# A change to a kernel

A Trainium2 kernel in raw Bass. Each change is traced through the code before it is run; then its result is given, and at the end why.

## The inputs

From the reference program:

~~~python
kernel_name = 'mk_adaln_attn_ffn_d1_seqx_r8_3b5f33'
~~~

The reference program's inputs, by name, type and shape:

~~~text
x: float32 [32, 128, 128]
cond_512: float32 [32, 64]
L0_cond_weight: float32 [128, 128]
L0_cond_bias: float32 [128]
L0_cond_affine_w: float32 [128, 64]
L0_cond_affine_b: float32 [128]
L0_attn_Wq: float32 [128, 1024]
L0_attn_Wk: float32 [128, 256]
L0_attn_Wv: float32 [128, 256]
L0_attn_Wpost: float32 [1024, 128]
L0_cond2_k_aff_w: float32 [128, 64]
L0_cond2_k_aff_b: float32 [128]
L0_cond2_k_w: float32 [128, 128]
L0_cond2_k_b: float32 [128]
L0_cond2_o_aff_w: float32 [128, 64]
L0_cond2_o_aff_b: float32 [128]
L0_cond2_o_w: float32 [128, 128]
L0_cond2_o_b: float32 [128]
L0_ffn_gate_w: float32 [8, 128]
L0_ffn_W1: float32 [8, 128, 128]
L0_ffn_b1: float32 [8, 128]
L0_ffn_W2: float32 [8, 128, 128]
L0_ffn_b2: float32 [8, 128]
~~~

## The kernel

This version passes the check below. Parts that the changes do not touch are left out, as marked.

~~~python
from contextlib import ExitStack
import numpy as np
import concourse.bass as bass
from concourse import mybir
F32 = mybir.dt.float32
BF16 = mybir.dt.bfloat16
I32 = mybir.dt.int32
ALU = mybir.AluOpType
ACT = mybir.ActivationFunctionType
AX = mybir.AxisListType
P = 128
BATCH = 32
# ... lines 13 to 18 left out
MH, MD = 16, 8
SHIFTS = MH // 2 + 1
# ... lines 21 to 29 left out
EARLY, RECENT = range(BATCH - 2 * QUAD), range(BATCH - 2 * QUAD, BATCH)
LOOP_FROM, LOOP_TO = 4, BATCH - 2
def build(nc, xT, condT, aff_wT, aff_b, mod_wT, mod_b, wq, wk, wv, wpost, gate_wT,
          w1, b1T, w2, b2, out):
    ctx = ExitStack()
    with ctx:
# ... lines 36 to 46 left out
        ones = sb("ones", [P, P])
# ... lines 48 to 90 left out
        pair = sb("pair", [P, SHIFTS, P])
        score = sb("score", [P, MH, 2 * MH])
        h_max = sb("h_max", [P, MH])
        shifted = sb("shifted", [P, MH, MH])
        weight = sb("weight", [P, 2, MH, MH])
        h_den = sb("h_den", [P, MH])
        h_rden = sb("h_rden", [P, MH])
        mix_lo = sb("mix_lo", [P, MH // 2, P])
        mix_part = sb("mix_part", [P, P])
        mix_hi = sb("mix_hi", [P, 2, MH // 2, P])
# ... lines 101 to 142 left out
        def key_out(b):
            return misc[1][:, 0:1, :] if s_is(b, BATCH - 1) else bank_x[1][:, 0:1, :]
        def mix_out(b):
            return bank_d[:, 0, :] if isinstance(b, int) and b >= BATCH - 3 else misc[1][:, 0, :]
        s_ld_mod, s_ld_modw, s_ld_x0, s_ld_x, s_ld_qkv = (sem("ld_mod"), sem("ld_modw"), sem("ld_x0"),
                                                         sem("ld_x"), sem("ld_qkv"))
        s_ld_post, s_ld_ffn = sem("ld_post"), sem("ld_ffn")
# ... lines 150 to 161 left out
        s_post_mm, s_x1T, s_x1s, s_kx_mm, s_kxT = sem("post_mm"), sem("x1T"), sem("x1s"), sem("kx_mm"), sem("kxT")
        s_kxn_mm, s_kx2, s_x1n_mm, s_x1n = sem("kxn_mm"), sem("kx2"), sem("x1n_mm"), sem("x1n")
        s_pair, s_score, s_twice, s_mirror = sem("pair"), sem("score"), sem("twice"), sem("mirror")
# ... lines 165 to 179 left out
        HALF = QUADS // 2
# ... lines 181 to 184 left out
        def unit(u):
            return (u // (QUADS - 1), u % (QUADS - 1)) if u < AHEAD * (QUADS - 1) else (u - AHEAD * (QUADS - 1), QUADS - 1)
        def n(b):
            return b + 1
        def need(eng, s, v):
            if not (isinstance(v, int) and v <= 0):
                eng.wait_ge(s, v)
        def has(b):
            return not isinstance(b, int) or 0 <= b < BATCH
# ... lines 194 to 201 left out
        def s_is(s, number):
            return isinstance(s, int) and s == number
        def late(s):
            return isinstance(s, int) and s > BATCH
        def col(b):
            return bass.ds(b * P, P)
        block = ctx.enter_context(nc.Block())
        @block.vector
        def _(dve):
            V = nc.vector
            V.memset(ones[:, :], 1.0).then_inc(s_zero, 1)
# ... lines 213 to 222 left out
            V.tensor_tensor(modw_sq[:, :, :], modw_sb[:, :, :], modw_sb[:, :, :], ALU.mult).then_inc(s_sq, 1)
            dve.wait_ge(s_style, 3)
            V.tensor_tensor(style_sq[:, :, :], style[:, :, :], style[:, :, :], ALU.mult).then_inc(s_sq, 1)
# ... lines 226 to 231 left out
            V.tensor_tensor(newton[:, :, :], inv_root[:, :, :], inv_root[:, :, :], ALU.mult).then_inc(s_demod, 1)
            dve.wait_ge(s_demod, 2)
            V.tensor_tensor(newton[:, :, :], newton[:, :, :], power[:, :, :], ALU.mult).then_inc(s_demod, 1)
            dve.wait_ge(s_demod, 3)
            V.tensor_scalar(newton[:, :, :], newton[:, :, :], -0.5, 1.5, ALU.mult, ALU.add).then_inc(s_demod, 1)
            dve.wait_ge(s_demod, 4)
            V.tensor_tensor(demod[:, :, :], newton[:, :, :], inv_root[:, :, :], ALU.mult).then_inc(s_demod, 1)
            dve.wait_ge(s_zero, 4)
            dve.wait_ge(s_owned, 3)
            def heads_max(s, i):
                p, first_w = i // 2, i % 2 * 2
                dve.wait_ge(s_s_mm, 4 * s + i + 1)
                need(dve, s_neg_mm, n(s - 1))
                V.tensor_reduce(bass.AP(row_max, first_w * (P + 1) + HPG * p, [[HPG * P, P], [P + 1, 2], [KEY, 2], [1, 1]]),
                                bank_s[:, :, :].rearrange("p (w h) t -> p w h t", h=2), AX.X, ALU.max).then_inc(s_max, 1)
            def normalise(s, part):
                dve.wait_ge(s_av_mm, 2 * s + part + 1)
                dve.wait_ge(s_rden, n(s))
                need(dve, s_post_mm, s)
                V.tensor_tensor(attT[:, HPG * part:HPG * (part + 1), :],
                                bank_a[part][:, :].rearrange("p (w q) -> p w q", q=P), inv_den[:, :, :],
                                ALU.mult).then_inc(s_attT, 1)
# ... lines 254 to 265 left out
            def first_choice(tiles):
                lg, rs, cd, fi = (part(t, tiles) for t in (logits, rest, cand, first))
                top, key_ = part(r_max, tiles), part(r_key, tiles)
                step(V.tensor_reduce(top, lg, AX.X, ALU.max))
                ROUTE_STEPS["exp", tiles[0]] = step(V.tensor_tensor(rs, lg, over_e(top), ALU.subtract))
                step(V.scalar_tensor_tensor(out=cd, in0=rs, scalar=0.0, in1=over_t(rank8, tiles),
                                            op0=ALU.is_equal, op1=ALU.mult))
                step(V.tensor_reduce(key_, cd, AX.X, ALU.max))
                step(V.tensor_tensor(fi, over_t(rank8, tiles), over_e(key_), ALU.is_equal))
            def second_choice(tiles, exps):
                rs, cd, fi, ch, gt = (part(t, tiles) for t in (rest, cand, first, chosen, gates))
                top, key_ = part(r_max, tiles), part(r_key, tiles)
                dve.wait_ge(s_rt_exp, exps)
                step(V.scalar_tensor_tensor(out=rs, in0=fi, scalar=-2.0, in1=gt, op0=ALU.mult, op1=ALU.add))
                step(V.tensor_reduce(top, rs, AX.X, ALU.max))
                step(V.tensor_tensor(cd, rs, over_e(top), ALU.is_equal))
                step(V.tensor_tensor(cd, cd, over_t(rank8, tiles), ALU.mult))
# ... lines 283 to 286 left out
            def ranked(into):
# ... lines 288 to 292 left out
                step(V.tensor_tensor(t88[:, :, :], t88[:, :, :], index8[:, :].unsqueeze(1).to_broadcast(wide), ALU.mult))
                step(V.tensor_reduce(order_f[:, :], t88[:, :, :], AX.X, ALU.add))
                return step(V.tensor_copy(into[:, :], order_f[:, :]))
            def count_ahead():
                dve.wait_ge(s_log_mm, 4)
                dve.wait_ge(s_const, 3)
                top, fi = part(r_max, EARLY), part(first, EARLY)
                lg = misc[0][:, :, :].rearrange("p w f -> p (w f)")[:, 0:len(EARLY) * EXPERTS].rearrange(
                    "p (t e) -> p t e", e=EXPERTS)
                step(V.tensor_reduce(top, lg, AX.X, ALU.max))
                ROUTE_STEPS["tops"] = step(V.tensor_tensor(fi, lg, over_e(top), ALU.is_ge))
                ROUTE_STEPS["count1"] = step(V.tensor_reduce(count[:, :], fi.rearrange("p t e -> p e t"), AX.X, ALU.add))
            def pick_ahead():
                dve.wait_ge(s_cnt1_mm, 1)
                step(V.scalar_tensor_tensor(out=key[:, :], in0=bank_s[:, 0, 0:EXPERTS], scalar=float(EXPERTS),
                                            in1=index8[:, :], op0=ALU.mult, op1=ALU.add))
                ROUTE_STEPS["pick"] = ranked(ahead_order)
                step(V.tensor_scalar(not_ahead[:, :], place[:, :], float(AHEAD), None, ALU.is_ge))
            def slot(s, j):
                a, c, h, d = s + 1, s - 1, s - 2, s - 3
                A, B, C, H, D = has(a), has(s), has(c), has(h), has(d)
                ja, jc, jh, jd = 1 - j, 1 - j, j, 1 - j
                def mixed(low):
                    if D:
                        dve.wait_ge(s_lo, 4 * d + 4)
                        dve.wait_ge(s_hi, 4 * d + 4)
                        V.tensor_tensor(mix_sum[:, :], low, mix_hi[:, jd, 0, :], ALU.add).then_inc(s_msum, 1)
                        dve.wait_ge(s_hrden, n(d))
                        dve.wait_ge(s_msum, n(d))
                        need(dve, s_mixT_mm, n(d - 1))
                        V.tensor_tensor(mix[:, :].rearrange("p (h e) -> p h e", e=MD),
                                        mix_sum[:, :].rearrange("p (h e) -> p h e", e=MD),
                                        h_rden[:, :].unsqueeze(2).to_broadcast([P, MH, MD]), ALU.mult).then_inc(s_mix, 1)
                def head_scores():
                    if H:
                        dve.wait_ge(s_pair, n(h))
                        need(dve, s_shifted, n(h - 1))
                        V.tensor_reduce(score[:, 0:SHIFTS, 0:MH], pair[:, :, :].rearrange("p r (h e) -> p r h e", e=MD),
                                        AX.X, ALU.add).then_inc(s_score, 1)
                def head_shift():
                    if H:
                        dve.wait_ge(s_mirror, n(h))
                        V.tensor_reduce(h_max[:, :], score[:, :, 0:MH].rearrange("p r h -> p h r"), AX.X,
                                        ALU.max).then_inc(s_hmax, 1)
                    if H:
                        dve.wait_ge(s_hmax, n(h))
                        need(dve, s_weight, n(h - 1))
                        V.tensor_tensor(shifted[:, :, :], score[:, :, 0:MH],
                                        h_max[:, :].unsqueeze(1).to_broadcast([P, MH, MH]),
                                        ALU.subtract).then_inc(s_shifted, 1)
                def own_copies():
                    if H:
                        dve.wait_ge(s_score, n(h))
                        V.tensor_reduce(score[:, 1:MH // 2, MH:2 * MH], score[:, 1:MH // 2, 0:MH].unsqueeze(3), AX.X,
                                        ALU.max).then_inc(s_twice, 1)
                        dve.wait_ge(s_twice, n(h))
                        top = MH // 2 - 1
                        V.tensor_reduce(score[:, SHIFTS:MH, 0:MH],
                                        bass.AP(score, top * (2 * MH - 1) + MH,
                                                [[2 * MH * MH, P], [-(2 * MH - 1), top], [1, MH], [1, 1]]),
                                        AX.X, ALU.max).then_inc(s_mirror, 1)
                def weight_sums():
                    dve.wait_ge(s_weight, n(d))
                    need(dve, s_mix, n(d - 1))
                    V.tensor_reduce(h_den[:, :], weight[:, jd, :, :].rearrange("p r h -> p h r"), AX.X,
                                    ALU.add).then_inc(s_hden, 1)
                def weight_inverses():
                    dve.wait_ge(s_hden, n(d))
                    V.reciprocal(h_rden[:, :], h_den[:, :]).then_inc(s_hrden, 1)
                def weighted_rows():
                    dve.wait_ge(s_weight, n(d))
                    need(dve, s_mix, n(d - 1))
                    V.tensor_tensor(mix_lo[:, :, :].rearrange("p r (h e) -> p r h e", e=MD),
                                    weight[:, jd, 0:MH // 2, :].unsqueeze(3).to_broadcast([P, MH // 2, MH, MD]),
                                    bass.AP(kx2, jd * 2 * P, [[4 * P, P], [MD, MH // 2], [MD, MH], [1, MD]]),
                                    ALU.mult).then_inc(s_lo, 1)
                def row_sum():
                    dve.wait_ge(s_lo, 4 * d + 1)
                    V.tensor_reduce(mix_part[:, :], mix_lo[:, :, :].rearrange("p r f -> p f r"), AX.X,
                                    ALU.add).then_inc(s_lo, 3)
                def attended():
                    dve.wait_ge(s_post_mm, n(c))
# ... lines 375 to 410 stand in the diff
                        weight_sums()
                        weight_inverses()
                        pick_ahead()
                    if C:
                        attended()
                    head_scores()
                    own_copies()
                    head_shift()
                    if D:
                        if s > BATCH:
                            weight_sums()
                            weight_inverses()
                        weighted_rows()
                        row_sum()
                        mixed(mix_part[:, :])
                    if s == BATCH + 2:
                        dve.wait_ge(s_log, 1)
                        dve.wait_ge(s_const, 3)
                        first_choice(EARLY)
                if not isinstance(s, int) or s < BATCH:
                    loop_slot()
                else:
                    drain_slot()
            slots(dve, slot)
            dve.wait_ge(s_log, 2)
            first_choice(RECENT)
            second_choice(range(BATCH), 2)
            ROUTE_STEPS["count"] = step(V.tensor_reduce(count[:, :], chosen[:, :, :].rearrange("p t e -> p e t"),
                                                        AX.X, ALU.add))
# ... lines 440 to 442 left out
            step(V.tensor_tensor(keep_loop[:, :], keep[:, :], not_ahead[:, :], ALU.mult))
            step(V.scalar_tensor_tensor(out=key[:, :], in0=keep_loop[:, :], scalar=-float(EXPERTS), in1=index8[:, :],
                                        op0=ALU.mult, op1=ALU.add))
# ... lines 446 to 450 left out
            step(V.tensor_tensor(gates[:, :, :], gates[:, :, :], over_e(r_max[:, :]), ALU.mult))
            step(V.tensor_tensor(gates[:, :, :], gates[:, :, :], chosen[:, :, :], ALU.mult))
            ROUTE_STEPS["gates"] = step(V.tensor_tensor(gates[:, :, :], gates[:, :, :], over_t(keep), ALU.mult))
            ROUTE_STEPS["loop"] = step(V.tensor_tensor(loop_gates[:, :, :], gates[:, :, :], over_t(not_ahead), ALU.mult))
# ... lines 455 to 461 left out
            def add_expert(k, q):
                dve.wait_ge(s_gate_now, k + 1)
                dve.wait_ge(s_e_mm, k * QUADS + q + 1)
                for t in range(QUAD):
                    tile = q * QUAD + t
                    V.scalar_tensor_tensor(out=acc_all[:, tile, :], in0=bank_e[q % 2][:, t, :],
                                           scalar=gate_run[:, k, tile:tile + 1], in1=acc_all[:, tile, :],
                                           op0=ALU.mult, op1=ALU.add).then_inc(s_e, 1)
# ... lines 470 to 479 left out
            with dve.Fori(2, runs) as k:
                with dve.Fori(0, QUADS // 2) as two:
                    q = two * 2
                    for i in range(2):
# ... lines 484 to 486 left out
                        for t in range(QUAD):
                            tile = (q + i) * QUAD + t
                            row = acc_all[:, bass.ds(tile, 1), :].rearrange("p a f -> p (a f)")
                            gate = gate_run[:, :, :].rearrange("p k t -> p (k t)")[:, bass.ds(k * BATCH + tile, 1)]
                            V.scalar_tensor_tensor(out=row, in0=bank_e[i][:, t, :], scalar=gate, in1=row,
                                                   op0=ALU.mult, op1=ALU.add).then_inc(s_e, 1)
        @block.sync
        def _(sp):
# ... lines 495 to 505 left out
            sp.dma_start(wpost_sb[:, :, :], wpost.rearrange("(c k) n -> k c n", k=P)).then_inc(s_ld_post, 16)
            sp.dma_start(gate_sb[:, :], gate_wT).then_inc(s_ld_post, 16)
# ... lines 508 to 521 left out
        def _(pe):
            mm = nc.tensor.matmul
            def keep_going(count):
                for _ in range(count):
                    mm(bank_a[1][:, 0:P], ones[:, :], ones[:, :], start=True, stop=True, skip_group_check=True)
# ... lines 527 to 545 left out
            def scores(s, j, g):
                need(pe, s_max, 4 * s + g)
                if g == 0:
                    need(pe, s_neg, s)
                pe.wait_ge(s_q16, 2 * s + g // 2 + 1)
                for w in range(2):
                    last = mm(bank_s[:, 2 * w:2 * w + 2, :], q16[:, j, g // 2, g % 2 * 2 + w, :], k16[:, j, g // 2, :, :],
                              start=(w == 0), stop=True, skip_group_check=True)
                last.then_inc(s_s_mm, 1)
# ... lines 555 to 568 left out
            def denominators(s):
                pe.wait_ge(s_prob, 4 * n(s))
                for g in range(GROUPS):
                    rows = slice(32 * g, 32 * (g + 1))
                    last = mm(bank_d[rows, :, :], ones[:, 0:32], prob[:, g, :, :], start=True, stop=True,
                              skip_group_check=True)
                last.then_inc(s_den_mm, 1)
# ... lines 576 to 587 left out
            def posts(b, part):
                pe.wait_ge(s_attT, 2 * b + part + 1)
                for k in range(4 * part, 4 * part + 4):
                    last = mm(bank_d[:, 0, :], wpost_sb[:, k, :], attT[:, k, :],
                              start=(k == 0), stop=(k == CHUNKS - 1))
                if part == 1:
                    last.then_inc(s_post_mm, 1)
            parts_early = [EARLY[a:b] for a, b in ((0, 6), (6, 13), (13, 19), (19, 24))]
            def gate_logits(tiles):
                pe.wait_ge(s_tok, tiles[-1] + 1)
                if tiles[0] == EARLY[0]:
                    pe.wait_ge(s_k, BATCH)
                    pe.wait_ge(s_v, BATCH)
                    pe.wait_ge(s_k16, 2 * BATCH)
                if tiles[0] == RECENT[0]:
                    pe.wait_ge(s_log, 1)
                for b in tiles:
                    last = mm(misc[0][:, :, :].rearrange("p w f -> p (w f)")[:, b * EXPERTS:(b + 1) * EXPERTS],
                              tok_all[:, col(b)], gate_sb[:, :], start=(b in (EARLY[0], RECENT[0])), stop=True,
                              skip_group_check=True)
                last.then_inc(s_log_mm, 1)
            def x1_transpose(quads):
                pe.wait_ge(s_x1T, BATCH)
# ... lines 611 to 621 left out
            def ahead_hidden(u):
                x, q = unit(u)
# ... lines 624 to 629 left out
            def ahead_output(u):
                x, q = unit(u)
                pe.wait_ge(s_ah, u + 1)
                need(pe, s_ao, u - 1)
                for t in range(QUAD):
                    last = mm(bank_a[u % 2][:, t * P:(t + 1) * P], hT[:, u % 2, t * P:(t + 1) * P],
                              w2_sb[:, bass.ds(picked[x], 1), :].rearrange("p a f -> p (a f)"),
                              start=(t == 0), stop=True, skip_group_check=True)
                last.then_inc(s_ao_mm, 1)
            def ahead(*units):
                for u in units:
                    ahead_output(u)
                    if u + 2 < UNITS:
                        ahead_hidden(u + 2)
            def slot(s, j):
                a, c, h, d = s + 1, s - 1, s - 2, s - 3
                A, B, C, H, D = has(a), has(s), has(c), has(h), has(d)
                ja = 1 - j
                final = s_is(s, BATCH - 1)
                def keys(b):
                    pe.wait_ge(s_x1s, n(b))
                    mm(key_out(b)[:, 0, :], modw_sb[:, 1, :], x1s[:, :], start=True, stop=True).then_inc(s_kx_mm, 1)
                def keys_turned(b):
                    pe.wait_ge(s_kxT, n(b))
                    nc.tensor.transpose(key_out(b)[:, 0, :], kxT[:, :], ident[:, :]).then_inc(s_kxn_mm, 1)
                def mixing_turned(b):
                    need(pe, s_tok, b)
                    pe.wait_ge(s_mix, n(b))
                    nc.tensor.transpose(mix_out(b), mix[:, :], ident[:, :]).then_inc(s_mixT_mm, 1)
                def tokens_made(b):
                    pe.wait_ge(s_mixT, n(b))
                    mm(mix_out(b), modw_sb[:, 2, :], mixT[:, :], start=True, stop=True).then_inc(s_o_mm, 1)
                def loop_slot():
                    if s_is(s, -1):
                        keep_going(8)
                    if final:
                        gate_logits(parts_early[0])
                    if A:
# ... lines 668 to 682 stand in the diff
                        scores_t(s, j, 0)
                    if A:
                        pe.wait_ge(s_q, 2 * a + 1)
                        for i in range(2):
                            mm(misc[0][:, i, :], wk_sb[:, i * P:(i + 1) * P], yT[:, :],
# ... lines 688 to 697 stand in the diff
                        keep_going(6)
# ... lines 699 to 706 stand in the diff
                        need(pe, s_q, 2 * a)
# ... lines 708 to 721 stand in the diff
                        if A:
                            pe.wait_ge(s_v, n(a))
# ... lines 724 to 735 stand in the diff
                    if D:
                        if A:
                            pe.wait_ge(s_q, 2 * n(a))
                        mixing_turned(d)
# ... lines 740 to 754 stand in the diff
                        pick()
                        pe.wait_ge(s_ld_ffn, 16 * (3 + P // EXPERTS))
                        ahead_hidden(0)
                        pe.wait_ge(s_tok, d)
                        keys(c)
                        ahead_hidden(1)
                        keys_turned(c)
                        pe.wait_ge(s_x1T, n(c))
                        ahead(0, 1, 2)
                        mixing_turned(d)
                        ahead(3)
                        tokens_made(d)
                    if s == BATCH + 1:
                        ahead(4, 5, 6)
                        mixing_turned(d)
                        ahead(7)
                        tokens_made(d)
                    if s == BATCH + 2:
                        ahead(8)
                        gate_logits(RECENT[:-1])
                        mixing_turned(d)
                        ahead_output(9)
                        tokens_made(d)
                        ahead_hidden(11)
                        gate_logits(RECENT[-1:])
                        ahead(10, 11)
                if isinstance(s, int) and s >= BATCH:
                    drain_slot()
                else:
# ... lines 784 to 787 left out
            mm(misc[0][:, 0, 0:EXPERTS], ones[:, :], count[:, :], start=True, stop=True).then_inc(s_cnt_mm, 1)
# ... lines 789 to 797 left out
            def hidden(q, i):
                mm(bank_t[i][:, :, :], w1_now[:, :], tok_all[:, bass.ds(q * QUAD * P, QUAD * P)],
                   start=True, stop=True).then_inc(s_h_mm, 1)
            def output(k, q, i):
# ... lines 802 to 804 left out
                for t in range(QUAD):
                    last = mm(bank_e[i][:, t, :], hT[:, i, t * P:(t + 1) * P],
                              w2_run[:, bass.ds(k, 1), :].rearrange("p a f -> p (a f)"),
# ... lines 808 to 846 left out
        def _(act):
            def f(out_, in_, func=ACT.Copy, **kw):
                return nc.scalar.activation(out_, in_, func, **kw)
            act.wait_ge(s_zero, 1)
            f(act_warm[:, :], ones[:, 0:1], ACT.Sqrt).then_inc(s_warm, 1)
# ... lines 852 to 867 left out
            def copy_q(b, j, half):
                act.wait_ge(s_q_mm, 2 * b + half + 1)
                need(act, s_t_mm, 4 * n(b - 2))
                need(act, s_q16, n(b - 2))
                f(qT[:, j, half, :, :], misc[half][:, :, :]).then_inc(s_q, 1)
            def invert_den(s):
                act.wait_ge(s_den_mm, n(s))
                need(act, s_rden, s)
                f(log_den[:, :, :], bank_d[:, :, :], ACT.Ln).then_inc(s_ln, 1)
                act.wait_ge(s_ln, n(s))
                need(act, s_attT, 2 * s)
                f(inv_den[:, :, :], log_den[:, :, :], ACT.Exp, scale=-1.0).then_inc(s_rden, 1)
# ... lines 880 to 893 left out
            def narrow_q(b, j, half):
                act.wait_ge(s_q, 2 * b + half + 1)
                need(act, s_s_mm, 4 * n(b - 2))
                f(q16[:, j, half, :, :], qT[:, j, half, :, :]).then_inc(s_q16, 1)
            picked = []
            def take_expert(x):
                picked.append(act.value_load(ahead_order[0:1, x:x + 1], min_val=0, max_val=EXPERTS - 1))
                f(ahead_w1[:, x, :], w1_sb[:, bass.ds(picked[x], 1), :].rearrange("p a f -> p (a f)")).then_inc(s_ah_w1, 1)
            def ahead_relu(u):
                x, q = unit(u)
                act.wait_ge(s_ah_mm, u + 1)
                need(act, s_ao_mm, u - 1)
                f(hT[:, u % 2, :], bank_t[u % 2][:, :, :].rearrange("p t f -> p (t f)"), ACT.Relu,
                  bias=b1_sb[:, bass.ds(picked[x], 1)]).then_inc(s_ah, 1)
            def ahead_keep(u):
                x, q = unit(u)
                act.wait_ge(s_ao_mm, u + 1)
                f(ahead_out[:, x, q * QUAD:(q + 1) * QUAD, :].rearrange("p t f -> p (t f)"),
                  bank_a[u % 2][:, :]).then_inc(s_ao, 1)
            def ahead(*units):
                for u in units:
                    ahead_keep(u)
                    if u + 2 < UNITS:
                        ahead_relu(u + 2)
            def slot(s, j):
                a, c, h, d = s + 1, s - 1, s - 2, s - 3
                A, B, C, H, D = has(a), has(s), has(c), has(h), has(d)
                ja, jc, jh, jd = 1 - j, 1 - j, j, 1 - j
                def head_weights():
                    if H:
                        act.wait_ge(s_shifted, n(h))
# ... lines 925 to 939 stand in the diff
                    act.wait_ge(s_demod, 5)
                    f(x1s[:, :], x_all[:, col(c)], scale=style[:, 1, bass.ds(c, 1)]).then_inc(s_x1s, 1)
                def keys_out():
                    act.wait_ge(s_kx_mm, n(c))
                    need(act, s_kxn_mm, n(c - 1))
                    act.wait_ge(s_demod, 5)
                    f(kxT[:, :], key_out(c)[:, 0, :], ACT.Identity, scale=demod[:, 1, bass.ds(c, 1)],
                      bias=modb_sb[:, 1:2]).then_inc(s_kxT, 1)
                def keys_twice():
                    act.wait_ge(s_kxn_mm, n(c))
                    need(act, s_lo, 4 * n(c - 2))
# ... lines 951 to 968 stand in the diff
                        take_expert(0)
                        x1_scaled()
                        take_expert(1)
                        ahead_relu(0)
                        keys_out()
                        ahead_relu(1)
# ... lines 975 to 995 stand in the diff
                        route_exp(RECENT)
                        ahead(10, 11)
# ... lines 998 to 1010 stand in the diff
                if A:
                    act.wait_ge(s_kv_mm, n(a))
                    need(act, s_t_mm, 4 * n(a - 2))
                    f(kT[:, ja, :, :], misc[0][:, 0:2, :]).then_inc(s_k, 1)
                    need(act, s_s_mm, 4 * n(a - 2))
# ... lines 1016 to 1050 stand in the diff
            def set_gate(k, e):
                f(gate_run[:, bass.ds(k, 1), :].rearrange("p a t -> p (a t)"),
                  loop_gates[:, :, bass.ds(e, 1)].rearrange("p t a -> p (t a)")).then_inc(s_gate_now, 1)
            def set_expert(k, e):
                f(w2_run[:, bass.ds(k, 1), :], w2_sb[:, bass.ds(e, 1), :]).then_inc(s_w2_now, 1)
            def set_hidden(e):
                f(b1_now[:, :], b1_sb[:, bass.ds(e, 1)]).then_inc(s_b1, 1)
                f(w1_now[:, :], w1_sb[:, bass.ds(e, 1), :].rearrange("p a f -> p (a f)")).then_inc(s_w1, 1)
            def relu(count, i):
                act.wait_ge(s_h_mm, count)
                f(hT[:, i, :], bank_t[i][:, :, :].rearrange("p t f -> p (t f)"), ACT.Relu,
                  bias=b1_now[:, :]).then_inc(s_h, 1)
            act.wait_ge(s_rt, ROUTE_STEPS["n"])
            e = act.value_load(order[0:1, 0:1], min_val=0, max_val=EXPERTS - 1)
            set_hidden(e)
            set_expert(0, e)
            runs = act.value_load(n_run[0:1, 0:1], min_val=3, max_val=EXPERTS - 1)
            act.wait_ge(s_b1, 1)
            for i in range(2):
                relu(i + 1, i)
            copy_x1(range(HALF, QUADS))
            act.wait_ge(s_rt, ROUTE_STEPS["loop"])
            set_gate(0, e)
            act.wait_ge(s_gT_mm, 1)
            f(gatesT[:, :, :], misc[1][:, 0:2, :]).then_inc(s_gT, 1)
            for x in range(AHEAD):
                f(ahead_gate[:, x, :], gates[:, :, bass.ds(picked[x], 1)].rearrange("p t a -> p (t a)")).then_inc(s_ah_gate, 1)
            def next_expert(k):
                e = act.value_load(order[0:1, bass.ds(k + 1, 1)], min_val=0, max_val=EXPERTS - 1)
                set_expert(k + 1, e)
# ... lines 1081 to 1109 left out
        def _(pool):
            G = nc.gpsimd
            G.memset(ident[:, :], 0.0).then_inc(s_blank, 1)
            G.memset(own_head[:, :, :, :], 0.0).then_inc(s_blank, 1)
            pool.wait_ge(s_blank, 2)
            G.affine_select(out=ident[:, :], in_=ident[:, :], compare_op=ALU.not_equal, fill=1.0, base=0,
                            pattern=[[-1, P]], channel_multiplier=1).then_inc(s_const, 1)
            G.affine_select(out=own_head[:, :, :, :], in_=own_head[:, :, :, :], compare_op=ALU.not_equal, fill=1.0,
                            base=0, pattern=[[-HPG, PAIRS], [-KEY, 2], [-1, HPG]],
                            channel_multiplier=1).then_inc(s_const, 1)
            pool.wait_ge(s_const, 2)
            pool.wait_ge(s_style, 3)
            def slot(s, j):
                a, c, h, d = s + 1, s - 1, s - 2, s - 3
                A, B, C, H, D = has(a), has(s), has(c), has(h), has(d)
                ja, jc, jh, jd = 1 - j, 1 - j, j, 1 - j
                def xs_of(b, jb):
                    need(pool, s_y_mm, n(b - 2))
                    pool.wait_ge(s_style, 3)
                    G.tensor_tensor(xs[:, jb, :], x_all[:, col(b)],
                                    style[:, 0, bass.ds(b, 1)].to_broadcast([P, P]), ALU.mult).then_inc(s_xs, 1)
                if isinstance(s, int) and s == -2:
                    pool.wait_ge(s_ld_x0, 16)
                if isinstance(s, int) and s + 2 == QUAD:
                    pool.wait_ge(s_ld_x, 32)
                if A:
                    pool.wait_ge(s_yT, n(a))
                if has(s + 2):
                    xs_of(s + 2, j)
                if A:
                    G.tensor_tensor(x_all[:, col(a)], x_all[:, col(a)], yT[:, :], ALU.add).then_inc(s_xy, 1)
                if D:
                    pool.wait_ge(s_weight, n(d))
                    need(pool, s_msum, n(d - 2))
                    G.tensor_tensor(mix_hi[:, jd, :, :].rearrange("p r (h e) -> p r h e", e=MD),
                                    weight[:, jd, MH // 2:MH, :].unsqueeze(3).to_broadcast([P, MH // 2, MH, MD]),
                                    bass.AP(kx2, jd * 2 * P + MD * MH // 2,
                                            [[4 * P, P], [MD, MH // 2], [MD, MH], [1, MD]]),
                                    ALU.mult).then_inc(s_hi, 1)
                    for i, r in enumerate((4, 2, 1)):
# ... lines 1150 to 1155 stand in the diff
                    G.tensor_tensor(pair[:, :, :],
                                    bass.AP(kx2, jc * 2 * P, [[4 * P, P], [0, SHIFTS], [1, P]]),
                                    bass.AP(kx2, jc * 2 * P, [[4 * P, P], [MD, SHIFTS], [1, P]]),
                                    ALU.mult).then_inc(s_pair, 1)
                if isinstance(s, int) and s == 0:
                    for e in range(EXPERTS):
                        G.memset(index8[:, e:e + 1], float(e))
                        last = G.memset(rank8[:, e:e + 1], float(EXPERTS - e))
                    last.then_inc(s_const, 1)
                    pool.wait_ge(s_const, 3)
            slots(pool, slot)
            pool.wait_ge(s_ah_gate, AHEAD)
            pool.wait_ge(s_ao, UNITS)
            for q in range(QUADS):
                quad = slice(q * QUAD, (q + 1) * QUAD)
                own = q < HALF
                if own:
                    G.tensor_tensor(ahead_out[:, 1, quad, :], ahead_out[:, 1, quad, :],
                                    ahead_gate[:, 1, quad].unsqueeze(2).to_broadcast([P, QUAD, P]),
                                    ALU.mult).then_inc(s_pool_step, 1)
                    pool.wait_ge(s_pool_step, 2 * q + 1)
                pool.wait_ge(s_scaled, scaled_by(q))
                G.tensor_tensor(ahead_out[:, 0, quad, :], ahead_out[:, 0, quad, :], ahead_out[:, 1, quad, :],
                                ALU.add).then_inc(s_pool_step, 1)
                pool.wait_ge(s_pool_step, 2 * q + 2 if own else HALF + q + 1)
                pool.wait_ge(s_b2, q + 1)
                pool.wait_ge(s_e, (2 if own else 2 + QUADS) * QUAD + QUAD * (q + 1))
                G.tensor_tensor(acc_all[:, quad, :], acc_all[:, quad, :], ahead_out[:, 0, quad, :],
                                ALU.add).then_inc(s_added, 1)
_INS = ("xT", "condT", "aff_wT", "aff_b", "mod_wT", "mod_b", "wq", "wk", "wv", "wpost", "gate_wT",
# ... lines 1186 to 1214 left out
~~~

## The check

Each version is built for the chip and then run in the instruction-level simulator with its race detector on. The run must end, and the outputs must be finite and agree with the reference within bounds. A version can fail by a data race, a semaphore race, a deadlock, NaN or inf, wrong values, a read of memory that it has not written, or a refusal by the build. The simulator fills memory that was never written with NaN and refuses most reads of bytes that still belong to an earlier tile.

## Change 1, to the kernel above

~~~diff
--- before.py
+++ after.py
@@ -375,36 +375,38 @@
                     dve.wait_ge(s_xy, n(c))
                     V.tensor_tensor(x_all[:, col(c)], bank_d[:, 0, :], x_all[:, col(c)], ALU.add).then_inc(s_x1T, 1)
                 def loop_slot():
+                    if B:
+                        heads_max(s, 3)
+                    if C:
+                        normalise(c, 1)
                     if D:
                         weight_sums()
                         weighted_rows()
-                    head_scores()
                     if C:
                         attended()
+                    head_scores()
+                    if D:
+                        row_sum()
                     if A:
                         heads_max(a, 0)
                     if D:
-                        row_sum()
+                        weight_inverses()
+                    mixed(mix_part[:, :])
                     if A:
                         heads_max(a, 1)
-                    if D:
-                        weight_inverses()
-                    mixed(mix_part[:, :])
                     head_shift()
-                    if A:
-                        heads_max(a, 2)
-                    if s_is(s, BATCH - 1):
-                        count_ahead()
-                    if B:
-                        normalise(s, 0)
                     if has(a + 1):
                         dve.wait_ge(s_y_raw, n(a + 1))
                         need(dve, s_kv_mm, n(a))
                         need(dve, s_xy, n(a))
                         V.tensor_scalar(yT[:, :], misc[0][:, 1, :], CLAMP, -CLAMP, ALU.min, ALU.max).then_inc(s_yT, 1)
+                    if s_is(s, BATCH - 1):
+                        count_ahead()
+                    if B:
+                        normalise(s, 0)
                     if A:
-                        heads_max(a, 3)
-                    if B:
+                        heads_max(a, 2)
+                    if s_is(s, BATCH - 1):
                         normalise(s, 1)
                 def drain_slot():
                     if s == BATCH:
@@ -668,15 +670,21 @@
                         pe.wait_ge(s_yT, n(a))
                         queries(a, 0)
                     if B:
+                        scores(s, j, 3)
+                    if has(d - 1):
+                        tokens_made(d - 1)
+                    if C:
+                        if isinstance(s, int) and c == 0:
+                            pe.wait_ge(s_ld_post, 32)
+                        posts(c, 0)
+                    if B:
                         pe.wait_ge(s_max, 4 * n(s))
                         for w in range(HPG):
                             last = mm(bank_s[:, w, :], row_max[:, w, :], ident16[:, :],
                                       start=(w == 0), stop=True, skip_group_check=True)
                         last.then_inc(s_neg_mm, 1)
                     if C:
-                        if isinstance(s, int) and c == 0:
-                            pe.wait_ge(s_ld_post, 32)
-                        posts(c, 0)
+                        posts(c, 1)
                     if s_is(s, 0):
                         keep_going(5)
                     if B:
@@ -688,10 +696,10 @@
                                start=(i == 0), stop=True, skip_group_check=True)
                         mm(misc[0][:, 2:4, :].rearrange("p a f -> p (a f)"), yT[:, :], wv_sb[:, :], start=False,
                            stop=True, skip_group_check=True).then_inc(s_kv_mm, 1)
-                    if C:
-                        posts(c, 1)
                     if final:
                         gate_logits(parts_early[1])
+                    if C:
+                        keys(c)
                     if B:
                         scores_t(s, j, 1)
                     if s_is(s, -1):
@@ -699,8 +707,6 @@
                     if A:
                         pe.wait_ge(s_k16, 2 * n(a))
                         scores(a, ja, 0)
-                    if C:
-                        keys(c)
                     if A:
                         if has(d - 1):
                             pe.wait_ge(s_tok, d)
@@ -708,14 +714,11 @@
                         queries(a, 1)
                     if final:
                         gate_logits(parts_early[2])
+                        gate_logits(parts_early[3])
+                    if C:
+                        keys_turned(c)
                     if A:
                         scores(a, ja, 1)
-                    if final:
-                        gate_logits(parts_early[3])
-                    if B:
-                        if C:
-                            pe.wait_ge(s_x1T, n(c))
-                        denominators(s)
                     if s_is(s, -1):
                         keep_going(3)
                     if has(a + 1):
@@ -724,12 +727,10 @@
                         pe.wait_ge(s_xs, n(a + 1))
                         mm(misc[0][:, 0, :], modw_sb[:, 0, :], xs[:, j, :], start=True, stop=True).then_inc(s_y_mm, 1)
                     if B:
+                        if C:
+                            pe.wait_ge(s_x1T, n(c))
+                        denominators(s)
                         attend(s, j, 0)
-                    if C:
-                        keys_turned(c)
-                    if A:
-                        scores(a, ja, 2)
-                    if B:
                         if C:
                             pe.wait_ge(s_kx2, n(c))
                         attend(s, j, 1)
@@ -740,15 +741,14 @@
                     if s_is(s, -1):
                         keep_going(3)
                     if A:
-                        scores(a, ja, 3)
-                    if D:
-                        tokens_made(d)
+                        scores(a, ja, 2)
                     if final:
                         pe.wait_ge(s_neg, BATCH)
                         pe.wait_ge(s_rt, ROUTE_STEPS["count1"])
                         mm(bank_s[:, 0, 0:EXPERTS], ones[:, :], count[:, :], start=True, stop=True).then_inc(s_cnt1_mm, 1)
                 def drain_slot():
                     if s == BATCH:
+                        tokens_made(d - 1)
                         posts(c, 0)
                         posts(c, 1)
                         keep_going(6)
@@ -925,15 +925,6 @@
                         need(act, s_mix, n(h - 2))
                         need(act, s_hi, 4 * n(h - 2))
                         f(weight[:, jh, :, :], shifted[:, :, :], ACT.Exp, scale=MIX_SCALE).then_inc(s_weight, 1)
-                def head_copies():
-                    if H:
-                        act.wait_ge(s_score, n(h))
-                        f(score[:, 1:MH // 2, MH:2 * MH], score[:, 1:MH // 2, 0:MH]).then_inc(s_twice, 1)
-                        act.wait_ge(s_twice, n(h))
-                        top = MH // 2 - 1
-                        f(score[:, SHIFTS:MH, 0:MH],
-                          bass.AP(score, top * (2 * MH - 1) + MH,
-                                  [[2 * MH * MH, P], [-(2 * MH - 1), top], [1, MH]])).then_inc(s_mirror, 1)
                 def x1_scaled():
                     act.wait_ge(s_x1T, n(c))
                     need(act, s_kx_mm, n(c - 1))
@@ -951,18 +942,19 @@
                     need(act, s_hi, 4 * n(c - 2))
                     f(kx2[:, jc, :].rearrange("p (r f) -> p r f", r=2),
                       key_out(c).to_broadcast([P, 2, P])).then_inc(s_kx2, 1)
-                def mixing_out():
+                def mixing_out(d):
                     act.wait_ge(s_mixT_mm, n(d))
                     need(act, s_o_mm, n(d - 1))
                     act.wait_ge(s_style, 3)
                     f(mixT[:, :], mix_out(d), scale=style[:, 2, bass.ds(d, 1)]).then_inc(s_mixT, 1)
-                def tokens_out():
+                def tokens_out(d):
                     act.wait_ge(s_o_mm, n(d))
                     act.wait_ge(s_demod, 5)
                     f(tok_all[:, col(d)], mix_out(d), ACT.Identity, scale=demod[:, 2, bass.ds(d, 1)],
                       bias=modb_sb[:, 2:3]).then_inc(s_tok, 1)
                 def drain_slot():
                     if s == BATCH:
+                        tokens_out(d - 1)
                         copy_logits(EARLY, 4)
                         act.wait_ge(s_ld_ffn, 16 * (3 + P // EXPERTS))
                         act.wait_ge(s_rt, ROUTE_STEPS["pick"])
@@ -975,21 +967,21 @@
                         keys_twice()
                         head_weights()
                         ahead(0, 1, 2)
-                        mixing_out()
+                        mixing_out(d)
                         ahead(3)
-                        tokens_out()
+                        tokens_out(d)
                     if s == BATCH + 1:
                         ahead(4)
                         head_weights()
                         ahead(5, 6)
-                        mixing_out()
+                        mixing_out(d)
                         ahead(7)
-                        tokens_out()
+                        tokens_out(d)
                     if s == BATCH + 2:
                         ahead(8)
-                        mixing_out()
+                        mixing_out(d)
                         ahead_keep(9)
-                        tokens_out()
+                        tokens_out(d)
                         ahead_relu(11)
                         copy_logits(RECENT, 6)
                         route_exp(EARLY)
@@ -998,13 +990,17 @@
                 if isinstance(s, int) and s >= BATCH:
                     drain_slot()
                     return
+                if A:
+                    copy_q(a, ja, 0)
+                    narrow_q(a, ja, 0)
                 if B:
                     act.wait_ge(s_neg_mm, n(s))
                     need(act, s_t_mm, 4 * n(s - 2))
                     f(neg_diag[:, j, :, :], bank_s[:, :, :], scale=-1.0).then_inc(s_neg, 1)
-                if A:
-                    copy_q(a, ja, 0)
-                    narrow_q(a, ja, 0)
+                if has(d - 1):
+                    tokens_out(d - 1)
+                if C:
+                    x1_scaled()
                 if B:
                     exp_scores(s, 0)
                     exp_scores(s, 1)
@@ -1016,35 +1012,32 @@
                     for half in range(2):
                         rows = slice(KEY * half, KEY * (half + 1))
                         f(k16[rows, ja, :, half, :], misc[0][rows, 0:2, :]).then_inc(s_k16, 1)
+                if C:
+                    keys_out()
+                if A:
                     need(act, s_av_mm, 2 * n(a - 2))
                     f(v[:, ja, :, :],
                       misc[0][:, 2:4, :].rearrange("p a (g e) -> p (a g) e", e=KEY)).then_inc(s_v, 1)
-                if C:
-                    x1_scaled()
                 if B:
                     exp_scores(s, 2)
                     exp_scores(s, 3)
                 if A:
                     copy_q(a, ja, 1)
                 if C:
-                    keys_out()
-                if A:
-                    narrow_q(a, ja, 1)
-                if B:
-                    invert_den(s)
-                head_copies()
+                    keys_twice()
                 if has(a + 1):
                     act.wait_ge(s_y_mm, n(a + 1))
                     need(act, s_yT, n(a))
                     act.wait_ge(s_demod, 5)
                     f(misc[0][:, 1, :], misc[0][:, 0, :], ACT.Identity, scale=demod[:, 0, bass.ds(a + 1, 1)],
                       bias=modb_sb[:, 0:1]).then_inc(s_y_raw, 1)
-                if C:
-                    keys_twice()
+                if A:
+                    narrow_q(a, ja, 1)
+                if B:
+                    invert_den(s)
                 head_weights()
                 if D:
-                    mixing_out()
-                    tokens_out()
+                    mixing_out(d)
             slots(act, slot)
             ahead(12, 13, 14, 15)
             copy_x1(range(HALF))
@@ -1150,6 +1143,15 @@
                         pool.wait_ge(s_hi, 4 * d + i + 1)
                         G.tensor_tensor(mix_hi[:, jd, 0:r, :], mix_hi[:, jd, 0:r, :], mix_hi[:, jd, r:2 * r, :],
                                         ALU.add).then_inc(s_hi, 1)
+                if H and (not isinstance(s, int) or s < BATCH):
+                    top = MH // 2 - 1
+                    own = score[:, 1:MH // 2, 0:MH]
+                    turned = bass.AP(score, top * (2 * MH - 1) + MH,
+                                     [[2 * MH * MH, P], [-(2 * MH - 1), top], [1, MH]])
+                    pool.wait_ge(s_score, n(h))
+                    G.tensor_tensor(score[:, 1:MH // 2, MH:2 * MH], own, own, ALU.max).then_inc(s_twice, 1)
+                    pool.wait_ge(s_twice, n(h))
+                    G.tensor_tensor(score[:, SHIFTS:MH, 0:MH], turned, turned, ALU.max).then_inc(s_mirror, 1)
                 if C:
                     pool.wait_ge(s_kx2, n(c))
                     need(pool, s_shifted, n(c - 1))
~~~

### Trace

1. Hunks in diff order.
 - DVE `loop_slot`: `heads_max(s, 3)` and `normalise(c, 1)` move to the start of the next slot, `heads_max(a, 2)` moves to the end, and `normalise(s, 1)` stays only in slot 31. The order of attended, head_scores, row_sum, mixed and yT changes. This touches bank_s, row_max, bank_a, attT and misc[0].
 - PE: `scores(.,3)` and `tokens_made(d - 1)` go to the next slot. Both posts come early, keys and keys_turned earlier, and denominators later. This touches bank_s, bank_d, misc[1] and key_out.
 - PE drain: `tokens_made(d - 1)` is added at s == BATCH.
 - ACT: `head_copies` is removed, `mixing_out(d)` and `tokens_out(d)` take an argument, and the slot is reordered.
 - Pool: the two score copies become `tensor_tensor` max, with s_twice and s_mirror.

2. Do the s_max and s_s_mm counts stay in order? In slot -1 PE issues scores(0,0..2) and DVE does heads_max(0,0..2). In slot 0 scores(0,3) needs s_max 3, then heads_max(0,3) waits for s_s_mm 4. Then neg waits for s_max 4, and scores(1,0) needs s_max 4 and s_neg 1. Slot 10 gives 43, 44, 44, 44. In slot 31, scores(31,3) needs 127 and neg needs 128. row_max is guarded by `need(dve, s_neg_mm, n(s - 1))`. For q16 and k16, scores(s, j, 3) reads parity j while ACT writes ja, behind `need(act, s_s_mm, 4 * n(a - 2))`, which scores(c,3) satisfied in slot c. The counts match.

3. attT counts. The DVE order is (0,0) in slot 0, (0,1) then (1,0) in slot 1, and so on, ending with (30,1), (31,0), (31,1) in slot 31. posts(c,0) waits 2c+1 and posts(c,1) waits 2c+2. normalise(s,0) overwrites attT part 0 after `need(dve, s_post_mm, s)`, which is posts(c) complete. ACT overwrites inv_den only after `need(act, s_attT, 2 * s)`, so normalise(c,1) has read it.

4. Is bank_d safe? posts(c,0) starts there. Its wait for attT 2c+1 implies s_rden n(c), hence Ln has read the denominators. Between posts(c,0) and posts(c,1) PE writes only bank_s, so no start flag clears the group's bits; the Trainium skill's PSUM page makes such a start the danger. denominators(s) waits for s_x1T n(c), after attended's read. No overlap appears.

5. key_out is `bank_x[1][:, 0:1, :]`, whose allocation is left out. Could it be another view of bank_a[1]? The wait for s_kx2 before `attend(s, j, 1)` suggests so. In that case keys(c) must follow normalise(c,1)'s read. PE does posts(c,1), waiting attT 2c+2, before keys(c), so it does. keys_turned waits for s_kxT, and attend(s,1) still waits for s_kx2. If it were instead a bank of scores_t, the old order would have put keys, waiting only for x1s, over results ACT had not yet exponentiated; that view does not fit.

6. misc[1] now carries a half-finished mixing across a slot. In slot 3 mixing_turned(0) writes it after s_q 2n(a), and mixing_out(0) reads it. In slot 4 tokens_made(0) waits for s_mixT 1, tokens_out(0) gives s_tok 1, and queries(5,1) waits for s_tok d = 1. In slot 31, tokens_made(27) comes first, then mixing_turned(28) with `need(pe, s_tok, b)` = 28. In slot 32, tokens_made(28) uses misc[1], since 28 < BATCH-3, and keys(31), also misc[1], comes after `pe.wait_ge(s_tok, d)` = 29. ACT's tokens_out(28) is first in its drain. mixT is guarded by `need(act, s_o_mm, n(d - 1))`. The loop begins at 4, where d-1 = 0, so has() being true for a symbolic slot is right.

7. Pool copies of score. The row is 16*32 = 512 elements. `own` is rows 1 to 7, columns 0 to 15, written to columns 16 to 31, disjoint. `turned` starts at 7*31+16 = 233, row 7 column 9, and steps -31 seven times, ending at row 1, columns 15 to 30. Output rows 9 to 15 are disjoint from it. Both operands are SBUF fp32, and max(x,x) is x. Nothing crosses partitions, and s_twice separates the pair.
 Overwrites: head_scores(h) waits for s_shifted n(h-1), which implies s_mirror n(h-1), so Pool has finished reading. Pool's copies wait for s_score n(h), hence after DVE's shifted(h-1) read. Slots 32 and 33 use DVE `own_copies` for h = 30, 31, and Pool is excluded by `s < BATCH`. Counts run 1 to 30 on Pool, then 31 and 32 on DVE, ordered through mirror and shifted.

8. Does a cycle exist in a steady slot, say 10 (a=11, c=9, h=8, d=7)?
 - PE: scores(10,3), tokens_made(6), posts(9,0), neg(10), posts(9,1). DVE: heads_max(10,3), normalise(9,1), which has bank and rden from slot 9, then weights of 7 from slot 9's ACT, then attended(9).
 - ACT: q, neg, tokens_out(6), x1_scaled(9), waiting s_x1T 10. PE goes on to scores_t once neg_diag is out, then kv, then keys(9), waiting s_x1s 10. No back edge.
 - ACT: exp, k, k16, keys_out(9), v. PE: scores(11,0), queries(11,1), keys_turned(9), scores(11,1), the last needing heads_max(11,0). DVE gets there after head_scores(8), whose pair(8) was Pool's slot 9, and row_sum(7).
 - ACT keys_twice(9) needs s_lo 32 and s_hi 32: row_sum(7) and Pool's reduction, which Pool does before its wait for s_score.
 - Pool mirror(8) needs head_scores(8), before DVE's wait for s_mirror. mixed(7) needs s_hi, already ahead of mirror on Pool.
 - y_mm(12) needs xs(12), early in Pool slot 10, then y_raw, then DVE yT(12). PE denominators, attend; DVE normalise(10,0). PE mixing_turned(7) needs s_mix 8, earlier on DVE; scores(11,2), then heads_max(11,2).
 - Pool pair(9) needs s_kx2 10 and s_shifted 9, both earlier than its next slot. All advance.

9. yT is one buffer. Its overwrite waits only for s_kv_mm n(a), while queries(a,1) also reads it. s_y_raw n(a+1) follows y_mm(a+1), issued after queries(a,1), and matmuls complete in program order, as the Trainium skill's TensorE page says.

10. Vector scratch. weight_inverses no longer directly follows weight_sums, yet it waits for s_hden. The h_rden overwrite follows weight_sums' wait for s_mix n(d-1). mix_part and mix_lo follow that same wait. `shifted` waits for s_weight n(h-1), done in the slot before.

11. Final slot. The four gate_logits need at most s_tok 24, and 28 tokens exist by then. count_ahead comes before normalise(31,0) and needs only s_log_mm 4 and s_const 3. PE's wait for count1 comes after attend(31,1) and mixing_turned(28), whose needs DVE meets before count_ahead. Could ACT's copy_logits read misc[0] together with count_ahead? It now follows tokens_out(28), whose matmul PE issues after the count1 wait, so they are ordered. DVE's normalise(31,1) needs attend(31,1), already issued; posts(31,1) in the drain gets 64.

12. Lines of scores_t, attend, exp_scores and queries are left out. Their relative order per bank on PE is kept (scores_t before attend, denominators before attend), so no printed line makes their waits short.

13. Weighing: no fault was found. The riskiest new access is tokens_made(d-1) in misc[1] across slots, closed by `pe.wait_ge(s_tok, d)` before queries(a,1). Next is keys(c) moved forward, closed by posts(c,1)'s wait for s_attT. The forecast is a pass, with residual doubt from the unseen helpers.

Verdict before the run: it passes the check (chance of passing: 86 in 100).

### Result

The version was refused by the build.

~~~text
AssertionError: tensor_tensor on nc.gpsimd: max with in0 dt.float32, in1 dt.float32 and out dt.float32 has no Pool-engine datapath: with a floating-point out the Pool engine runs only pow, or add, subtract and mult on floating-point inputs (neuron-cc: NCC_IBIR766 "the Pool engine only supports pow/add/subtract/mult for float TensorTensor", or NCC_IXCG966 / NCC_IXCG083 when in0 is a 32- or 64-bit integer); use nc.vector.tensor_tensor
  line 1102, in build: @block.gpsimd
  line 1168, in _: slots(pool, slot)
  line 196, in slots: slot(s, s % 2)
  line 1152, in slot: G.tensor_tensor(score[:, 1:MH // 2, MH:2 * MH], own, own, ALU.max).then_inc(s_twice, 1)
~~~

## Trying a fix

The build refuses a `tensor_tensor` on `nc.gpsimd` with op max and `in0`, `in1` and `out` all float32. For a floating-point output the message allows that instruction only pow, or add, subtract and mult. Its line 1152 is the `s_twice` copy of `score[:, 1:MH // 2, 0:MH]`, which change 1 added to Pool when it removed ACT's `head_copies`. The `s_mirror` line below uses the same `ALU.max` on float32 `turned` and would be refused next. Max of a value with itself only moves it, so a repair has to supply an exact move on Pool that keeps both patterns, waits and increments. `G.tensor_copy` does this with one input and no ALU op. Returning the copies to ACT or DVE would undo the change's purpose. The other printed Pool `tensor_tensor` lines use mult or add.

~~~diff
--- before.py
+++ after.py
@@ -1150,7 +1150,7 @@
                                      [[2 * MH * MH, P], [-(2 * MH - 1), top], [1, MH]])
                     pool.wait_ge(s_score, n(h))
-                    G.tensor_tensor(score[:, 1:MH // 2, MH:2 * MH], own, own, ALU.max).then_inc(s_twice, 1)
+                    G.tensor_copy(score[:, 1:MH // 2, MH:2 * MH], own).then_inc(s_twice, 1)
                     pool.wait_ge(s_twice, n(h))
-                    G.tensor_tensor(score[:, SHIFTS:MH, 0:MH], turned, turned, ALU.max).then_inc(s_mirror, 1)
+                    G.tensor_copy(score[:, SHIFTS:MH, 0:MH], turned).then_inc(s_mirror, 1)
                 if C:
                     pool.wait_ge(s_kx2, n(c))
~~~

Both refused instructions become float32 copies of [P, 7, 16] patterns, so no max remains on Pool. The bytes read and written, the waits and the counts stay as they were, and no space is added. The remaining risks are that the build may dislike the copy's row step of -31, and that the refusal hid a race or deadlock in the reordered slots, whose helpers are partly left out. The printed waits still order the steady slots, so a pass is likelier. Chance of passing: 79 in 100.

The patched version passed the check.

The run confirms that copies without max build and that the reordered slots pass; nothing was run on a chip. For the check the patch cures the fault: it adds no wait and gives up no part of the change. The forecast's "Both refused instructions" goes too far, since the build stopped at the first copy. No run tested the second copy alone, and the printed code shows no other place to mend.

## Why change 1 failed

The rule comes from the build's message: Pool's `tensor_tensor` with a floating-point output accepts pow, or add, subtract and mult on floating-point inputs, and nothing else. Before the change no such instruction held these copies: the loop used ACT activations in `head_copies`, and the drain uses `V.tensor_reduce` with `ALU.max` on the Vector engine. The build stops while it emits the instruction, so no wait or schedule is involved.

On a chip. The build refuses this version, so no program exists and nothing reaches a chip.

The trace in hindsight. Step 7 went wrong. It closed the Pool copies with "Both operands are SBUF fp32, and max(x,x) is x". That checks memory, dtype and arithmetic, but assumes that Pool has max for those dtypes. The start it worked out (233) and the last row (row 1, from column 15) are right and do not bear on the refusal. Its "steps -31 seven times" miscounts: the pattern has seven rows and so six steps, 233 - 6 * 31 = 47.

The printed code gave a reason to ask. Every other Pool `tensor_tensor` shown uses `ALU.mult` or `ALU.add`, and the drain's max copies stand on `V.tensor_reduce`. That is a hint, not proof; the limit itself is a rule of the builder.

Step 9 says the overwrite of yT "waits only for s_kv_mm n(a)". The code also waits for `s_y_raw`, which the step itself uses next, and for `s_xy`, which it omits; its conclusion stands.

Step 10 says that `weight_inverses` "no longer directly follows weight_sums". In the loop it did not directly follow before either: `weighted_rows()` and several other calls stood between them. The wait for `s_hden` orders the pair in both versions.

Step 11 says that "28 tokens exist by then" for all four `gate_logits` calls. PE issues `gate_logits(parts_early[0])` before `tokens_made(27)` in slot 31, so at most 27 tokens exist for that call. It needs only 6, and the last part needs 24, so the conclusion stands.

Step 13 ranked the misc[1] access as the riskiest and passed over the instructions that were new to an engine. The patched version keeps the reordering that the step worried about, and it passed.

To carry over. When a change moves a copy or elementwise step onto Pool as a `tensor_tensor`, check the ALU operation against what Pool accepts for those dtypes before tracing semaphores: for a floating-point output the message allows pow, or add, subtract and mult on floating-point inputs, so max is refused.
